# A change to a kernel

A Trainium2 kernel in Tile. Each change is traced through the code before it is run; then its result is given, and at the end why.

## The reference

~~~python
import numpy as np
import jax
import jax.numpy as jnp
def _softmax(x, axis=-1):
    return jax.nn.softmax(x, axis=axis)
def _gelu(x):
    return jax.nn.gelu(x, approximate=True)
def _silu(x):
    return jax.nn.silu(x)
def _sigmoid(x):
    return jax.nn.sigmoid(x)
def _layernorm(x, axis=-1, eps=1e-05):
    m = jnp.mean(x, axis=axis, keepdims=True)
    v = jnp.var(x, axis=axis, keepdims=True)
    return (x - m) / jnp.sqrt(v + eps)
def _scatter_add(tgt, idx, src, axis=0):
    return tgt.at[idx].add(src)
def _segment_sum(src, seg, n):
    return jax.ops.segment_sum(src, seg, n)
kernel_name = 'mk_gnn_resnorm_d1_gnn_r8_8e77fd'
def setup_inputs(seed: int=0):
    np.random.seed(seed)
    _w = jnp.asarray
    def _rec_inputs():
        import jax
        import jax.numpy as jnp
        _gk = jax.random.key(seed)
        x = -0.000202 + 1 * jax.random.normal(jax.random.fold_in(_gk, 1), (12500, 128), jnp.float32)
        _s = jax.random.randint(jax.random.fold_in(_gk, 2), (200000,), 0, 12500, jnp.int32)
        _d = jax.random.randint(jax.random.fold_in(_gk, 3), (200000,), 0, 12500, jnp.int32)
        _loop = jnp.arange(12500, dtype=jnp.int32)
        src = jnp.concatenate([_s, _d, _loop])
        dst = jnp.concatenate([_d, _s, _loop])
        _o = jnp.argsort(dst, stable=True)
        src = src[_o]
        dst = dst[_o]
        edge_attr_64 = -5.3897e-05 + 0.999841 * jax.random.normal(jax.random.fold_in(_gk, 11), (412500, 64), jnp.float32)
        return (x, src, dst, edge_attr_64)
    x, src, dst, edge_attr_64 = _rec_inputs()
    def _L0_gnn_setup():
        import jax, jax.numpy as jnp
        import numpy as np
        N, E, D, DE, H = (6250, 50000, 128, 64, 8)
        EPS = 1e-05
        SLOPE = 0.2
        key = jax.random.key(seed)
        ks = jax.random.split(key, 16)
        def lin(k, fan_in, fan_out):
            return (jax.random.normal(k, (fan_in, fan_out), jnp.float32) / np.sqrt(fan_in)).astype(jnp.float32)
        return {'node_features': jax.random.normal(ks[0], (N, D), jnp.float32), 'edge_features': jax.random.normal(ks[1], (E, DE), jnp.float32), 'Wn': lin(ks[2], D, D), 'bn': jnp.zeros((D,), jnp.float32), 'Wq': lin(ks[3], D, D), 'bq': jnp.zeros((D,), jnp.float32), 'Wk': lin(ks[4], D, D), 'bk': jnp.zeros((D,), jnp.float32), 'Wv': lin(ks[5], D, D), 'bv': jnp.zeros((D,), jnp.float32), 'We': lin(ks[6], DE, D), 'be': jnp.zeros((D,), jnp.float32), 'A1': lin(ks[7], 3 * D, D), 'b1': jnp.zeros((D,), jnp.float32), 'A2': lin(ks[8], D, H), 'b2': jnp.zeros((H,), jnp.float32), 'gamma': jnp.ones((D,), jnp.float32), 'beta': jnp.zeros((D,), jnp.float32), 'edge_index': jax.random.randint(ks[9], (2, E), 0, N, dtype=jnp.int32)}
    _L0_gnn_all = _L0_gnn_setup()
    _L0_gnn_in = {k: v for k, v in _L0_gnn_all.items() if k in ('Wn', 'bn', 'Wq', 'bq', 'Wk', 'bk', 'Wv', 'bv', 'We', 'be', 'A1', 'b1', 'A2', 'b2', 'gamma', 'beta')}
    del _L0_gnn_all
    return {'x': x, 'src': src, 'dst': dst, 'edge_attr_64': edge_attr_64, 'L0_gnn_Wn': _L0_gnn_in['Wn'], 'L0_gnn_bn': _L0_gnn_in['bn'], 'L0_gnn_Wq': _L0_gnn_in['Wq'], 'L0_gnn_bq': _L0_gnn_in['bq'], 'L0_gnn_Wk': _L0_gnn_in['Wk'], 'L0_gnn_bk': _L0_gnn_in['bk'], 'L0_gnn_Wv': _L0_gnn_in['Wv'], 'L0_gnn_bv': _L0_gnn_in['bv'], 'L0_gnn_We': _L0_gnn_in['We'], 'L0_gnn_be': _L0_gnn_in['be'], 'L0_gnn_A1': _L0_gnn_in['A1'], 'L0_gnn_b1': _L0_gnn_in['b1'], 'L0_gnn_A2': _L0_gnn_in['A2'], 'L0_gnn_b2': _L0_gnn_in['b2'], 'L0_gnn_gamma': _L0_gnn_in['gamma'], 'L0_gnn_beta': _L0_gnn_in['beta']}
def reference(x, src, dst, edge_attr_64, L0_gnn_Wn, L0_gnn_bn, L0_gnn_Wq, L0_gnn_bq, L0_gnn_Wk, L0_gnn_bk, L0_gnn_Wv, L0_gnn_bv, L0_gnn_We, L0_gnn_be, L0_gnn_A1, L0_gnn_b1, L0_gnn_A2, L0_gnn_b2, L0_gnn_gamma, L0_gnn_beta):
    import jax
    import jax.numpy as jnp
    def _L0_gnn_ref(node_features, edge_features, Wn, bn, Wq, bq, Wk, bk, Wv, bv, We, be, A1, b1, A2, b2, gamma, beta, edge_index):
        import jax, jax.numpy as jnp
        import numpy as np
        N, E, D, DE, H = (6250, 50000, 128, 64, 8)
        EPS = 1e-05
        SLOPE = 0.2
        num_nodes = node_features.shape[0]
        h = node_features @ Wn + bn
        q = node_features @ Wq + bq
        k = node_features @ Wk + bk
        v = node_features @ Wv + bv
        eh = edge_features @ We + be
        src, tgt = (edge_index[0], edge_index[1])
        attn_in = jnp.concatenate([q[src], k[tgt], eh], axis=-1)
        hmid = jax.nn.leaky_relu(attn_in @ A1 + b1, SLOPE)
        scores = jax.nn.leaky_relu(hmid @ A2 + b2, SLOPE)
        w = jax.nn.softmax(scores.mean(axis=-1), axis=0)
        out = jax.ops.segment_sum(w[:, None] * v[tgt], src, num_segments=num_nodes)
        y = h + out
        mu = y.mean(axis=-1, keepdims=True)
        var = y.var(axis=-1, keepdims=True)
        return gamma * (y - mu) / jnp.sqrt(var + EPS) + beta
    edge_index = jnp.stack([src, dst])
    x = _layernorm(x + _L0_gnn_ref(x, edge_attr_64, L0_gnn_Wn, L0_gnn_bn, L0_gnn_Wq, L0_gnn_bq, L0_gnn_Wk, L0_gnn_bk, L0_gnn_Wv, L0_gnn_bv, L0_gnn_We, L0_gnn_be, L0_gnn_A1, L0_gnn_b1, L0_gnn_A2, L0_gnn_b2, L0_gnn_gamma, L0_gnn_beta, edge_index), axis=-1)
    return x
_drawn_inputs = setup_inputs
def setup_inputs(seed=0):
    import zlib
    import numpy as np
    out = dict(_drawn_inputs(seed))
    spreads = {'L0_gnn_bn': (0.0, 0.1),
     'L0_gnn_bq': (0.0, 0.8),
     'L0_gnn_bk': (0.0, 0.8),
     'L0_gnn_bv': (0.0, 2.0),
     'L0_gnn_be': (0.0, 0.8),
     'L0_gnn_b1': (0.0, 0.8),
     'L0_gnn_b2': (0.0, 0.8),
     'L0_gnn_gamma': (1.0, 0.2),
     'L0_gnn_beta': (0.0, 0.1)}
    factors = {'edge_attr_64': 55.476,
     'L0_gnn_Wq': 64.0,
     'L0_gnn_Wk': 58.138,
     'L0_gnn_Wv': 64.0,
     'L0_gnn_We': 56.515,
     'L0_gnn_A1': 55.839,
     'L0_gnn_A2': 53.817}
    for name, (base, spread) in spreads.items():
        noise = np.random.default_rng([zlib.crc32(name.encode()), seed]).standard_normal(out[name].shape)
        drawn = base * np.exp(spread * noise) if base else spread * noise
        out[name] = jnp.asarray(drawn.astype(out[name].dtype))
    for name, factor in factors.items():
        out[name] = (out[name] * factor).astype(out[name].dtype)
    return out
~~~

## The kernel

This version passes the check below. Parts that the changes do not touch are left out, as marked.

~~~python
from contextlib import ExitStack
import numpy as np
import concourse.bass as bass
import concourse.tile as tile
from concourse import bass_isa, mybir
from concourse._compat import with_exitstack
from concourse.masks import make_identity
FP = mybir.dt.float32
# ... lines 9 to 14 stand in the diff
PSUM = bass.MemoryType.PSUM
DRAM = bass.MemoryType.DRAM
P = 128
D = 128
DE = 64
H = 8
EPS = 1e-5
SLOPE = 0.2
NB = 7
GT = 8
CG = 4
BLKS = 6
MORE = 2
ROWS = 3
# ... lines 29 to 35 stand in the diff
LATE = 3
# ... lines 37 to 42 stand in the diff
        cut = [groups * c // 403 for c in CUTS] + [groups]
        self.parts = list(zip(cut[:-1], cut[1:]))
        def means(g0, g1):
            return [
                (min(e, g1 * GT * P) - g0 * GT * P) * max(0, -(-(n - b) // nb)) / n
                for b in range(nb)
            ]
        self.tiles = [
            max(-(-int(np.ceil(m + 4.4 * m**0.5)) // P) for m in means(*part))
            for part in self.parts
        ]
        most = max(self.tiles)
        self.cap = most * P
        self.trash = GT * P
        self.rows = nb * self.cap + self.trash
        self.fill = [
            [min(most, -(-int(most * P - m + 4.5 * m**0.5) // P)) for m in means(*part)]
            for part in self.parts[:TABS]
        ]
        self.lo = [[(most - f) * P for f in fill] for fill in self.fill]
        self.gate = max(
            g for g in range(self.parts[0][1])
            if all(m + 4.5 * m**0.5 <= lo for m, lo in zip(means(0, g), self.lo[0]))
        )
    def bounds(self):
        out = []
        first = np.arange(self.nb + 1) * self.cap
        for p in range(NP):
# ... lines 71 to 77 left out
):
    nc = tc.nc
    nb = x.shape[1]
    rows = P * nb
    T = src.shape[1]
    G = T // GT
    HALF = GT * P // 2
    const = ctx.enter_context(tc.tile_pool(name="gconst", bufs=1))
    dram = ctx.enter_context(tc.tile_pool(name="gdram", bufs=1, space=DRAM))
    tq = dram.tile([rows, D], FP, name="tq")
    tk = dram.tile([rows, D], FP, name="tk")
    tv = dram.tile([rows, D], FP, name="tv")
    acc = [dram.tile([rows + P, D], FP, name=f"acc{r}") for r in range(R)]
    srcI = const.tile([P, T], I32)
    nc.sync.dma_start(out=srcI, in_=src)
    nc.vector.tensor_scalar(srcI, srcI, rows - 1, None, op0=ALU.min)
    dstI = const.tile([P, T], I32)
# ... lines 95 to 108 left out
    def row_bcast(ap, n, name):
        t = const.tile([P, n], FP, name=name)
        nc.scalar.dma_start(out=t, in_=ap.to_broadcast([P, n]))
# ... lines 112 to 118 left out
    with tc.tile_pool(name="gprep", bufs=1) as prep, tc.tile_pool(
        name="gnodes", bufs=3
    ) as nodes, tc.tile_pool(name="gpprep", bufs=1, space=PSUM) as pprep, tc.tile_pool(
        name="gpnode", bufs=4, space=PSUM
    ) as pnode:
# ... lines 124 to 137 left out
        for g in range(nb // NB):
            xt = nodes.tile([D, NB, P], FP)
            nc.sync.dma_start(out=xt, in_=xT[:, g * NB : (g + 1) * NB, :])
            ns = nodes.tile([P, 4, NB, D], FP)
            for j in range(NB):
                pn = pnode.tile([P, 4 * D], FP)
                nc.tensor.matmul(pn, xt[:, j, :], Wf, start=True, stop=True)
                nc.vector.tensor_add(
                    ns[:, :, j, :],
# ... lines 147 to 149 left out
            for s, t in enumerate((tq, tk, tv, acc[0][:rows, :])):
                nc.sync.dma_start(
                    out=t.rearrange("(p b) d -> p b d", p=P)[:, g * NB : (g + 1) * NB, :],
                    in_=ns[:, s, :, :],
# ... lines 154 to 164 left out
    with tc.tile_pool(name="gea", bufs=3) as eap, tc.tile_pool(
        name="ggath", bufs=3
    ) as gp, tc.tile_pool(name="ghid", bufs=4) as hp, tc.tile_pool(
        name="gph", bufs=5, space=PSUM
    ) as php, tc.tile_pool(name="gpsc", bufs=2, space=PSUM) as pscp:
        for c0 in range(0, G, CG):
            ng = min(CG, G - c0)
            nt = ng * GT
# ... lines 173 to 212 left out
    t0 = n_edges // P
# ... lines 214 to 231 left out
    with tc.tile_pool(name="gvg", bufs=3) as vp, tc.tile_pool(
        name="gsel", bufs=2 * GT + 2
    ) as sp, tc.tile_pool(name="gscr", bufs=2) as scrp, tc.tile_pool(
        name="gidx", bufs=3
    ) as ip, tc.tile_pool(name="gso", bufs=3) as op_, tc.tile_pool(
        name="gpT", bufs=4, space=PSUM
    ) as pTp, tc.tile_pool(name="gpo", bufs=4, space=PSUM) as pop:
# ... lines 239 to 295 left out
    with tc.tile_pool(name="gfin", bufs=2) as fp, tc.tile_pool(name="gst", bufs=4) as stp:
# ... lines 297 to 312 left out
def first_layer(nc, prep, pprep, WqT, WkT, WeT, Wv, Wn, A1, bq, bk, be, bv, bn, b1):
# ... lines 314 to 322 left out
    for i, b in enumerate((bq, bk, be)):
# ... lines 324 to 329 left out
    nc.sync.dma_start(out=bias[:, 2, :], in_=bv.to_broadcast([P, D]))
    nc.sync.dma_start(out=bias[:, 3, :], in_=bn.to_broadcast([P, D]))
    b1_b = prep.tile([P, D], FP)
    nc.sync.dma_start(out=b1_b, in_=b1.to_broadcast([P, D]))
# ... lines 334 to 344 left out
    for s in range(3):
        nc.tensor.matmul(
            pb, cols[:, s : s + 1].to_broadcast([D, P]), A1s[:, s, :],
# ... lines 348 to 351 left out
def two_norms(nc, fp, stp, y, xs, gamma_b, beta_b, eps, out, norms=None):
# ... lines 353 to 363 left out
    def normed(to, y, mv, rstd):
        if norms is not None:
            off = stp.tile([P, NB], FP)
            nc.vector.scalar_tensor_tensor(
                off, mv[:, :, 0], -1.0, rstd, op0=ALU.mult, op1=ALU.mult
            )
            for j in range(NB):
                norms.activation(
                    to[:, j, :], y[:, j, :], AF.Identity, bias=off[:, j : j + 1],
# ... lines 373 to 375 left out
        for j in range(NB):
            nc.vector.tensor_scalar(
                to[:, j, :], y[:, j, :], mv[:, j, 0:1], rstd[:, j : j + 1],
                op0=ALU.subtract, op1=ALU.mult,
            )
    def wide(b):
        return b.rearrange("p (o d) -> p o d", o=1).to_broadcast([P, NB, D])
# ... lines 383 to 391 left out
    ctx, tc, plan, flag, x, xT, src, dst, dst_g, bounds, xN, ea, WqT, WkT, WeT, Wv, Wn, A1, A2,
    bq, bk, be, bv, bn, b1, b2, gamma, beta, out,
):
    nc = tc.nc
    nb = plan.nb
    T = src.shape[1]
    G = T // GT
    NBK = nb + 1
# ... lines 400 to 406 stand in the diff
    atab = [dram.tile([P, nb, D], FP, name=f"atab{p}") for p in range(NP)]
    rtab = [dram.tile([plan.rows, WR], FP, name=f"rtab{k}") for k in range(TABS)]
    dtab = dram.tile([G, EG], U8, name="dtab")
    stab = dram.tile([G, 1], I32, name="stab")
    ident = const.tile([P, P], FP)
    make_identity(nc, ident)
    identB = const.tile([P, P], BF)
    nc.vector.tensor_copy(identB, ident)
    iotaE = const.tile([P, P, 4], BF)
    nc.gpsimd.iota(iotaE, pattern=[[1, P], [0, 4]], base=0, channel_multiplier=0,
                   allow_small_or_imprecise_dtypes=True)
    iotaP = const.tile([P, 1], FP)
    nc.gpsimd.iota(iotaP, pattern=[[0, 1]], base=0, channel_multiplier=1,
# ... lines 420 to 425 left out
    nc.vector.tensor_reduce(A2s[:, H : H + 1], A2s[:, :H], AX.X, ALU.add)
    for j, part in enumerate((1.0, -1.0)):
        nc.vector.tensor_scalar(
            A2s[:, H + 1 + j : H + 2 + j], A2s[:, H : H + 1], part * SLOPE / (1 - SLOPE), None,
            op0=ALU.mult,
# ... lines 431 to 435 left out
    nc.vector.tensor_reduce(b2_r[:, H : H + 1], b2_r[:, :H], AX.X, ALU.add)
    for j, part in enumerate((1.0, -1.0)):
        nc.vector.tensor_scalar(
            b2_r[:, H + 1 + j : H + 2 + j], b2_r[:, H : H + 1], part * SLOPE / (1 - SLOPE), None,
            op0=ALU.mult,
        )
    nc.vector.memset(b2_r[:, H : H + 1], 0.0)
    b2_d = dram.tile([32, 1], FP, name="b2_d")
# ... lines 444 to 460 left out
    zeros = dram.tile([P, fmax, WR], FP, name="zeros")
# ... lines 462 to 467 left out
    def fill(k, n):
        b, top = 0, plan.tiles[k]
        while b < nb:
# ... lines 471 to 474 left out
            if a < top:
                yield b, m, a, top - a
            b += m
    def fill_top(k, n):
        top, most = plan.tiles[k], plan.cap // P
        if top < most:
            for b in range(0, nb, n):
                yield b, min(n, nb - b), top, most - top
    def fill_piece(k, b, m, a, f, source=None):
        cap = plan.cap
        piece = nc.sync.dma_start(
# ... lines 486 to 490 left out
            .to_broadcast([P, m, f * WR]),
# ... lines 492 to 496 left out
    TM = max(min(2, WIDTH // t) * t for t in plan.tiles)
# ... lines 498 to 504 left out
    ng = nb // NB
# ... lines 506 to 511 left out
    def kv_biased(ns, j, pn):
        nc.vector.tensor_add(
            ns[:, j, :, :], pn[:, : 2 * D].rearrange("p (s d) -> p s d", s=2), bias_kv
# ... lines 515 to 517 left out
    with tc.tile_pool(name="prep", bufs=1) as prep, tc.tile_pool(
        name="pprep", bufs=1, space=PSUM
    ) as pprep, tc.tile_pool(name="pnode", bufs=4, space=PSUM) as pnode:
# ... lines 521 to 527 left out
        ns = prep.tile([P, NB, 2, D], FP, name="ns")
        for j in range(NB):
            kv_biased(ns, j, kv_product(xt, pnode, j))
        skv = prep.tile([P, NB, 3, 2, D], BF, name="skv")
        rest = ns
        for s in range(3):
            nc.vector.tensor_copy(skv[:, :, s, :, :], rest)
            if s < 2:
                less = prep.tile([P, NB, 2, D], FP, name=f"less{s}")
                nc.vector.tensor_tensor(less, rest, skv[:, :, s, :, :], op=ALU.subtract)
                rest = less
        nc.sync.dma_start(out=kv_rows(0), in_=skv.rearrange("p b s t d -> p (b s t d)"))
# ... lines 540 to 546 stand in the diff
    twin = const.tile([P, T], U8)
    start = const.tile([1, G], I32)
    chunks = [(0, min(CH, G))] + [
        (g, min(g + CH // 2, G)) for g in range(CH, G, CH // 2)
    ]
    mm = const.tile([P, 2, len(chunks)], FP)
    nc.vector.memset(mm, 0.0)
    def edges(tmp, c, size):
        g0, g1 = chunks[c]
        m = g1 - g0
        dI = tmp.tile([size, EG], I32, name="dI")
        nc.sync.dma_start(out=dI[:m, :], in_=dst_g[g0:g1, :])
        ts = slice(g0 * GT, g1 * GT)
        sI = tmp.tile([P, size * GT], I32, name="sI")
        nc.sync.dma_start(out=sI[:, : m * GT], in_=src[:, ts])
        yield
        first = tmp.tile([size, 1], FP, name="first")
        nc.vector.tensor_scalar(
            first[:m, :], dI[:m, 0:1], float(nb * P - SPAN - 1), 0.0,
# ... lines 566 to 570 left out
        dl = tmp.tile([size, EG], BF, name="dl")
        nc.vector.tensor_scalar(dl[:m, :], dI[:m, :], first[:m, :], None, op0=ALU.subtract)
        row = tmp.tile([size, 1], I32, name="row")
        nc.vector.tensor_scalar(row[:m, :], first[:m, :], 3.0, None, op0=ALU.mult)
        nc.sync.dma_start(out=stab[g0:g1, :], in_=row[:m, :])
        yield
        nc.vector.tensor_reduce(mm[:m, 0, c : c + 1], dl[:m, :], AX.X, ALU.max)
        yield
        nc.vector.tensor_reduce(mm[:m, 1, c : c + 1], dl[:m, :], AX.X, ALU.min)
        nc.sync.dma_start(out=start[:, g0:g1], in_=stab[g0:g1, :].rearrange("g o -> o g"))
        yield
        q = tmp.tile([P, size * GT], FP, name="q")
        qm, sm = q[:, : m * GT], sI[:, : m * GT]
        nc.vector.tensor_scalar(
            qm, sm, 1.0 / nb, 0.5 / nb - 0.5, op0=ALU.mult, op1=ALU.add
        )
        nc.vector.tensor_scalar(qm, qm, 1.5 * 2.0**23, None, op0=ALU.add)
        nc.vector.tensor_scalar(qm, qm, 1.5 * 2.0**23, None, op0=ALU.subtract)
        yield
        nc.vector.tensor_copy(srcl[:, ts], qm)
        pad = tmp.tile([P, size * GT], FP, name="pad")
        nc.vector.tensor_scalar(
            pad[:, : m * GT], sm, nb * P - 0.5, float(nb), op0=ALU.is_gt, op1=ALU.mult
        )
        yield
        nc.vector.scalar_tensor_tensor(qm, qm, -float(nb), sm, op0=ALU.mult, op1=ALU.add)
# ... lines 597 to 599 left out
        tw = tmp.tile([P, size * GT], BF, name="tw")
        nc.vector.memset(tw, 0.0)
        tg = tw[:, : m * GT].rearrange("p (g t) -> p g t", t=GT)
        for d in range(1, GT):
            if d % 2:
                yield
            same = tmp.tile([P, size, GT], BF, name="same")
            nc.vector.tensor_tensor(
                same[:, :m, d:], bg[:, :, d:], bg[:, :, : GT - d], op=ALU.is_equal
# ... lines 609 to 611 left out
    with tc.tile_pool(name="tmp", bufs=1) as tmp:
        for _ in edges(tmp, 0, CH):
            pass
    def spans():
        lim = const.tile([P, 2], FP)
        for i, (op, most) in enumerate(((ALU.max, SPAN - 1.0), (ALU.min, 0.0))):
            nc.vector.tensor_reduce(lim[:, i : i + 1], mm[:, i, :], AX.X, op)
            sign = 1.0 if op == ALU.max else -1.0
            nc.vector.tensor_scalar(
                bad[:, i : i + 1], lim[:, i : i + 1], sign, -sign * most, op0=ALU.mult, op1=ALU.add
            )
    node = const.tile([P, 1], FP)
    nc.vector.tensor_scalar(node, iotaP, 1.0 / 3, -1.0 / 3, op0=ALU.mult, op1=ALU.add)
    nc.vector.tensor_scalar(node, node, 1.5 * 2.0**23, None, op0=ALU.add)
    nc.vector.tensor_scalar(node, node, 1.5 * 2.0**23, None, op0=ALU.subtract)
    spare = const.tile([P, 1], FP)
    nc.vector.tensor_scalar(
        spare, node, SPAN - 0.5, -512.0, op0=ALU.is_gt, op1=ALU.mult
    )
    nc.vector.tensor_add(node, node, spare)
    above = const.tile([P, P], BF)
# ... lines 633 to 637 left out
    rest = const.tile([P, P], BF)
    nc.vector.tensor_scalar(rest, above, -1.0, 1.0, op0=ALU.mult, op1=ALU.add)
    making = ctx.enter_context(ExitStack())
    def far(name, bufs, **k):
        return making.enter_context(tc.tile_pool(name=name, bufs=bufs, side="right", **k))
# ... lines 643 to 652 left out
    qp = pool("qs", 3)
    slp = pool("sl", 7)
    rowp = pool("row", 2)
    op_ = pool("oht", 3)
# ... lines 657 to 681 left out
    def make(p):
# ... lines 683 to 712 left out
        def onehots(g):
            if g >= G:
                return
            oh = lp.tile([P, 2, NBK, 4], BF)
# ... lines 717 to 731 left out
            for r in (slice(0, 3),) if g + 1 < G or first else (slice(0, 2), slice(2, 3)):
                to = wide[:, r, : 3 * P]
                cols = slice(3 * P * r.start, min(3 * P * r.stop, ids.shape[1]))
                if r.start:
                    to = to[:, :, : cols.stop - cols.start]
# ... lines 737 to 857 left out
        for g in range(g0, g1):
            yield
# ... lines 860 to 865 left out
            yield
            evacuate(g, 0, pk)
            yield
            before(g + 1)
            yield
            pk = rows(g, 2)
            masked(g + 1)
            yield
# ... lines 874 to 878 left out
            yield
        if p == NP - 1:
            ended()
    units = []
    for p, t in enumerate(plan.tiles):
        wide = max(1, min(2, WIDTH // t))
        units += [
            (p, list(range(b, min(b + wide, nb))), t) for b in range(0, nb, wide)
        ]
    NU = len(units)
# ... lines 889 to 896 left out
    def spare_buffer(i):
        j = i - (NU - sum(p == NP - 1 for p, _, _ in units))
        return int(j >= 0 and j % (BLKS + MORE) % (BLKS // MORE + 1) == BLKS // MORE)
    def lags(p, nk):
        L, e = 2 * nk, 1
        turn = 11 if nk > 3 else 12
        if p == NP - 1:
            return last_lags(nk)
        f = L + 4 + 3 * e
        return dict(
# ... lines 907 to 910 left out
            select=f + 1 + e, weigh=f + 3 + e, add=f + 5 + e, total=f + 4 + e + L,
            store=f + 7 + e + L,
        )
    def last_lags(nk):
        L, e = 2 * nk, int(nk > 3)
        turn, f = 12 + e, L + 6 + e
        return dict(
# ... lines 918 to 920 left out
            old=f - 1, lowered=f + 6 + e, select=f + 1 + e, weigh=f + 3 + e, add=f + 5 + e,
            total=f + 4 + e + L, store=f + 7 + e + L,
        )
    def sums_of(bp):
        plans, s0, first, free, done, starts, ends = [], 19, None, ([], []), [], {}, {}
        for p, bs, t in units:
            nt = len(bs) * t
            nk = -(-nt // 4)
            o = lags(p, nk)
            if plans:
                s0 += plans[-1][4]["every"]
            mine = free[spare_buffer(len(plans))]
# ... lines 933 to 935 left out
            s0 = max(s0, load_at + lead - 1)
            if first is not None:
                s0 = max(s0, first - o["maxima"])
            if len(done) > 1:
                s0 = max(s0, done[-2] + 1 - o["heads"])
            load_at = max(load_at, s0 - lead)
            mine.append(s0 + o["total"] - 1)
            done.append(s0 + o["total"])
            first = s0 + o["maxima"] + 2 * nk
            starts.setdefault(p, load_at)
            ends[p] = load_at
            plans.append((nt, nk, s0, load_at, o))
# ... lines 948 to 950 left out
        def load(i):
            p, bs, t = units[i]
            cap, n, m = plan.cap, plans[i][0], len(bs)
            rt = (late["blk"] if spare_buffer(i) else bp).tile([P, TM, WR], FP, name="rt")
            nc.sync.dma_start(
                out=rt[:, :n, :].rearrange("p (u t) w -> p u (t w)", u=m),
                in_=rtab[p % TABS][bs[0] * cap : (bs[0] + m) * cap, :]
                .rearrange("(u c) w -> u c w", u=m)[:, : t * P, :]
                .rearrange("u (p t) w -> p u (t w)", p=P),
            )
# ... lines 961 to 967 stand in the diff
            )
            state[i]["qs"] = qs
        def sources(i):
            st, nt = state[i], plans[i][0]
            st["sl"] = slp.tile([P, TM], BF, name="sl")
            p, bs, t = units[i]
            nc.vector.scalar_tensor_tensor(
                st["sl"][:, :nt], masks[p][:, bs[0] * t : (bs[-1] + 1) * t], -1e30,
                st["rt"][:, :nt, 2 * D], op0=ALU.mult, op1=ALU.add,
            )
        def turn(i):
            st, nt = state[i], plans[i][0]
            st["pT"] = late.get("turn", pscp).tile([P, 4 * P], FP, name="psc")
            nc.tensor.matmul(
                st["pT"][:nt, :P], st["sl"][:, :nt], identB, start=True, stop=True
            )
        def turned(i):
            st, nt = state[i], plans[i][0]
            st["slT"] = scp.tile([TM, P], U8, name="slT")
            nc.vector.tensor_scalar(
                st["slT"][:nt, :], st.pop("pT")[:nt, :P], 0.0, None, op0=ALU.max
            )
        def put(i):
            st, nt = state[i], plans[i][0]
            st["row"] = srow.tile([TM, P], U8, name="row")
            nc.sync.dma_start(out=st["row"][:nt, :], in_=st.pop("slT")[:nt, :])
        def spread(i):
            st, nt = state[i], plans[i][0]
            st["rowB"] = late.get("row", rowp).tile([P, TM * P], U8, name="rowB")
            nc.sync.dma_start(
                out=st["rowB"][:, : nt * P],
                in_=st.pop("row")[:nt, :].rearrange("t e -> (t e)")[None, :]
                .to_broadcast([P, nt * P]),
# ... lines 1001 to 1010 stand in the diff
            oh = st["oh"].pop(k)
            turns[0] += 1
            ph = (late["ph"] if late and turns[0] % 4 > 1 else php).tile(
                [D, 4 * P], FP, name="ph"
            )
            for j in range(n):
                nc.tensor.matmul(
                    ph[:, j * P : (j + 1) * P], st["rt"][:, t0 + j, :D], ident,
                    is_transpose=True, start=(j == 0), stop=False,
                )
            t, j0 = units[i][2], t0
# ... lines 1022 to 1031 stand in the diff
                st["hm"][t0 - c] = hp.tile([D, TM * P], FP, name="hm")
            st["ph", k] = ph
        def sloped(i, t0, c, n, k):
            hm = state[i]["hm"][t0 - c][:, c * P : (c + n) * P]
            nc.scalar.activation(hm, state[i]["ph", k][:, : n * P], AF.Copy, scale=SLOPE)
        def leaky(i, t0, c, n, k):
            hm, ph = state[i]["hm"][t0 - c][:, c * P : (c + n) * P], state[i].pop(("ph", k))
            nc.vector.tensor_tensor(hm, ph[:, : n * P], hm, op=ALU.max)
        def slices(m):
            sw = -(-m // 4)
            return sw, [(j, min(sw, m - j)) for j in range(0, m, sw)]
        def scores(i, t0, m):
# ... lines 1044 to 1047 left out
            for q, (j, n) in enumerate(sl):
# ... lines 1049 to 1052 left out
            full = sum(n == sw for _, n in sl)
            st["z"] = psc, [(0, 32 * full, sw)] + [
                (32 * q, 32 * q + 32, n) for q, (_, n) in enumerate(sl) if q >= full
            ]
        def above_zero(i):
            st = state[i]
            psc, pieces = st["z"]
            st["z"] = z = zp_.tile([P, 4 * P], FP, name="z")
            for p0, p1, n in pieces:
# ... lines 1062 to 1064 left out
        def heads(i, t0, m):
# ... lines 1066 to 1070 left out
            for j in range(sw):
                nv = sum(n > j for _, n in sl)
# ... lines 1073 to 1077 left out
        def maxima(i):
            st, nt = state[i], plans[i][0]
            st["S"] = scp.tile([P, TM], FP, name="S")
            nc.vector.scalar_tensor_tensor(
                st["S"][:, :nt], st["sl"][:, :nt], 0.0, st["psS"][:, :nt],
                op0=ALU.min, op1=ALU.add,
            )
            st["mx"] = scp.tile([P, 1], FP, name="mx")
            nc.vector.tensor_reduce(st["mx"], st["S"][:, :nt], AX.X, ALU.max)
        def maximum(i):
            st = state[i]
            psS = st["psS"]
            nc.tensor.matmul(
                psS[:, :P], st.pop("mx").to_broadcast([P, P]), ident, start=True, stop=True
            )
        def reference(i):
# ... lines 1094 to 1096 left out
            nc.vector.tensor_reduce(m1, psS[:, :P], AX.X, ALU.max)
            nc.vector.scalar_tensor_tensor(
                ref[:, u : u + 1], m1, -1.0 / H, ref[:, last[0] : last[0] + 1],
                op0=ALU.mult, op1=ALU.min,
            )
            last[0] = u
        def weights(i):
            st, nt, u = state[i], plans[i][0], i
            st["w"] = scp.tile([P, TM], FP, name="w")
            nc.scalar.activation(
                st["w"][:, :nt], st.pop("S")[:, :nt], AF.Exp, bias=ref[:, u : u + 1],
                scale=1.0 / H, accum_out=sums[:, u : u + 1],
            )
        def select(i, t0, n):
            st = state[i]
            ohs = selp.tile([P, P, 4], BF, name="ohs")
            nc.vector.tensor_tensor(
                ohs[:, :, :n], iotaE[:, :, :n],
                st["sl"][:, t0 : t0 + n].rearrange("p (o t) -> p o t", o=1)
                .to_broadcast([P, P, n]),
                op=ALU.is_equal,
# ... lines 1118 to 1128 left out
        def before_it(i):
            p, bs, _ = units[i]
            if p:
                old = oldp.tile([P, 2, D], FP, name="old")
                nc.sync.dma_start(out=old[:, : len(bs), :], in_=atab[p - 1][:, bs[0] : bs[-1] + 1, :])
                state[i]["old"] = old
        def lowered(i):
            p, bs, _ = units[i]
            here, m = refs[:, bs[0] : bs[-1] + 1], len(bs)
# ... lines 1138 to 1142 left out
            nc.scalar.activation(here, ref[:, i : i + 1].to_broadcast([P, m]), AF.Copy)
        def add(i, t0, n):
            st, t = state[i], units[i][2]
# ... lines 1146 to 1152 left out
        def total(i):
            st, (p, bs, _) = state[i], units[i]
            m, psS = len(bs), st.pop("psS")
# ... lines 1156 to 1161 left out
            old, by = st.pop("old"), st.pop("by")
            for u in range(m):
                nc.vector.scalar_tensor_tensor(
                    st["part"][:, u, :], old[:, u, :], by[:, u : u + 1],
                    psS[:, (1 + u) * P : (2 + u) * P], op0=ALU.mult, op1=ALU.add,
                )
        def store(i):
            p, bs, _ = units[i]
# ... lines 1170 to 1175 stand in the diff
            do(s0 + o["turn"], turn, i)
            do(s0 + o["turned"], turned, i)
# ... lines 1178 to 1186 stand in the diff
                do(s + o["leaky"], leaky, i, c, c, n, k, late=1)
            do(s0 + o["scores"], scores, i, 0, nt)
            do(s0 + o["above"], above_zero, i)
            do(s0 + o["heads"], heads, i, 0, nt)
            do(s0 + o["maxima"], maxima, i)
            do(s0 + o["maximum"], maximum, i, late=1)
            do(s0 + o["reference"], reference, i)
            do(s0 + o["weights"], weights, i)
            do(s0 + o["old"], before_it, i)
            do(s0 + o["lowered"], lowered, i)
            for j, t0 in enumerate(range(0, nt, 4)):
                n = min(4, nt - t0)
                do(s0 + o["select"] + 2 * j, select, i, t0, n)
                do(s0 + o["weigh"] + 2 * j, weigh, i, t0, n)
                do(s0 + o["add"] + 2 * j, add, i, t0, n)
            do(s0 + o["total"], total, i)
            do(s0 + o["store"], store, i)
        tail = plans[NU - sum(p == NP - 1 for p, _, _ in units)][3]
        closing(bp, do, tail, s0 + o["weights"], s0 + o["store"])
        order = lambda at: [(fn, args) for _, fn, args in sorted(at, key=lambda x: x[0])]
        return [order(steps.get(s, [])) for s in range(max(steps) + 1)], [
            max(starts[p] - HOLD, ends[p - 1] + 1) if p else 0 for p in range(NP)
        ]
    def closing(bp, do, s0, s1, s2):
        gb = {}
        def wide(b):
            return b.rearrange("p (o d) -> p o d", o=1).to_broadcast([P, NB, D])
        def three(b, k):
            return b[:, k * NB * D : (k + 1) * NB * D].rearrange("p (b d) -> p b d", d=D)
        def rows_x(g):
# ... lines 1217 to 1219 left out
            nc.sync.dma_start(out=t[:, NB * D : NB * D + D], in_=beta.to_broadcast([P, D]))
# ... lines 1221 to 1226 left out
        def load_gamma():
            gb["gamma"] = late["gamma"].tile([P, D], FP, name="gamma")
            nc.sync.dma_start(out=gb["gamma"], in_=gamma.to_broadcast([P, D]))
        for g in range(ng):
            do(s0 + 24 + 12 * g, rows_x, g)
            do(s0 + 30 + 12 * g, moved, g)
            do(s0 + 34 + 12 * g, put_x, g)
        do(s0 + 30, load_gamma)
# ... lines 1235 to 1242 left out
        def whole():
            gb["zp"] = scp.tile([P, 1], FP, name="zp")
            nc.vector.tensor_mul(gb["zz"], sums, gb["fac"])
            nc.vector.tensor_reduce(gb["zp"], gb["zz"], AX.X, ALU.add)
# ... lines 1247 to 1254 left out
        def scaled_all():
            nc.vector.tensor_scalar(gb["facs"], gb["facs"], gb["rs"], None, op0=ALU.mult)
        def checked(k):
            if k == 0:
                gb["bd"] = scp.tile([P, 1], FP, name="bd")
                nc.vector.tensor_reduce(gb["bd"], bad, AX.X, ALU.max)
# ... lines 1261 to 1264 left out
            else:
                b1x = scp.tile([1, 1], FP, name="b1x")
                nc.vector.tensor_reduce(b1x, gb["pm"][0:1, P : 2 * P], AX.X, ALU.max)
# ... lines 1268 to 1277 left out
        def fetch(st):
            bl = st["bl"]
            rt = bp.tile([P, TM, WR], FP, name="rt").rearrange("p t w -> p (t w)")
            for k, (name, of) in enumerate((("hs", htab), ("part", atab[NP - 1]), ("xs", xtab))):
# ... lines 1282 to 1295 left out
        def diagonals(st):
            t = late["end"].tile([P, 2, 2, WR], FP, name="rec").rearrange("p a b w -> p (a b w)")
            st["dg"] = three(t, 0)
            nc.gpsimd.tensor_mul(
                st["dg"], wide(ident),
                gb["facs"][:, st["bl"]].rearrange("p (b o) -> p b o", o=1)
                .to_broadcast([P, NB, D]),
# ... lines 1303 to 1322 left out
        def stats(st, k):
# ... lines 1324 to 1328 left out
            for n, name in enumerate(("sum", "dif", "rstd", "off")):
# ... lines 1330 to 1332 left out
        def spread(st, k):
# ... lines 1334 to 1336 left out
            nc.vector.scalar_tensor_tensor(dif, dif, 0.25, dif, op0=ALU.mult, op1=ALU.mult)
            nc.vector.tensor_add(st["sum", k], s6[:, :, 1], s6[:, :, 4])
            nc.vector.scalar_tensor_tensor(
                rstd, rstd, 1.0 / D, dif, op0=ALU.mult, op1=ALU.add
# ... lines 1341 to 1343 left out
        def scales(st, k):
            nc.vector.reciprocal(st["rstd", k], st["rstd", k])
            nc.vector.scalar_tensor_tensor(
                st["off", k], st["sum", k], -0.5, st["rstd", k], op0=ALU.mult, op1=ALU.mult
            )
        def normed(st, to, k):
            for j in range(NB):
                nc.scalar.activation(
                    st[to][:, j, :], st["y", k][j], AF.Identity, bias=st["off", k][:, j : j + 1],
# ... lines 1353 to 1356 left out
        groups = [dict(bl=slice(g * NB, (g + 1) * NB)) for g in range(ng)]
        def at(s, t, fn, *args):
            if 0 <= t < ng:
                do(s, fn, groups[t], *args)
        first = s1 + 8
        for t in range(-2, ng + 3):
            s = first + t
            at(s, t + 2, fetch)
            at(s, t + 1, diagonals)
            at(s, t - 1, gained)
            at(s, t + 1, joined)
            at(s, t - 1, added)
            at(s, t, stats, 1)
            at(s, t - 3, scales, 2)
            at(s, t - 3, normed, "o", 2)
            at(s, t, spread, 1)
            at(s, t, root, 1)
            at(s, t - 2, stats, 2)
            at(s, t, scales, 1)
            at(s, t - 2, spread, 2)
            at(s, t, normed, "n1", 1)
            at(s, t - 2, root, 2)
            at(s, t - 3, leave)
    tab_pool = ctx.enter_context(ExitStack())
    xp, np_, tmp = (
        tab_pool.enter_context(tc.tile_pool(name=name, bufs=bufs))
        for name, bufs in (("xq", 2), ("nq", 1), ("eq", 1))
# ... lines 1384 to 1393 stand in the diff
                rest = less
                yield
    def tables():
        jobs = [(True, c) for c in range(1, ng)] + [(False, g) for g in range(ng)]
        xts = {}
        def load_x(i):
            if i < len(jobs):
                kv, g = jobs[i]
# ... lines 1402 to 1406 left out
        yield
        for i, (kv, g) in enumerate(jobs):
            load_x(i + 1)
            xt = xts.pop(i)
            ns = np_.tile([P, NB, 2, D], FP, name=f"ns{i % 2}")
            w, bias = (Wkv, bias_kv) if kv else (Wqh, bias_qh)
            for j in range(NB + 1):
# ... lines 1414 to 1420 left out
                if j:
                    nc.vector.tensor_tensor(
                        ns[:, j - 1, :, :].rearrange("p s d -> p (s d)"), before[:, : 2 * D],
                        bias.rearrange("p s d -> p (s d)"), op=ALU.add,
                    )
                yield
            sp = np_.tile([P, NB, 3, 2, D], BF, name="sp")
            if kv:
                yield from parts3([sp[:, :, s, :, :] for s in range(3)], ns, 2)
                nc.sync.dma_start(
                    out=kv_rows(g), in_=sp.rearrange("p b s t d -> p (b s t d)")
# ... lines 1432 to 1441 stand in the diff
                    out=qtab[:, bl, :], in_=sq.rearrange("p b s o d -> p b (s o d)")
                )
            yield
    def later():
        for c in range(1, len(chunks)):
            yield from edges(tmp, c, CH // 2)
            yield
    def covered():
        most = np_.tile([1, G], FP, name="most")
        g = 0
        while g < G:
            h = g
            while h < G and ready.get(h, ng) == ready.get(g, ng):
                h += 1
            nc.vector.memset(most[:, g:h], float(3 * NB * P * ready.get(g, ng) - P))
            g = h
        nc.vector.tensor_tensor(most, start, most, op=ALU.subtract)
        nc.vector.tensor_reduce(bad[0:1, 2 + 2 * NP : 3 + 2 * NP], most, AX.X, ALU.max)
    with tc.manual_schedule():
        done = 0
        for p in range(NP + 1):
            a = make(p) if p < NP else iter(())
            na = 6 * (plan.parts[p][1] - plan.parts[p][0]) if p < NP else 0
            if p == 1:
                steps, starts = sums_of(pool("blk", BLKS))
            if p == NP:
# ... lines 1468 to 1475 left out
            until = 0 if p == 0 else starts[p] if p < NP else len(steps)
            n0 = na * 9 // 10
            fills = []
            if p == 0:
                i0 = 0
                for k, i1 in enumerate((6 * plan.gate - 12, n0)):
                    pieces = list(fill(k, 2))
                    fills += [
                        (i0 + (i1 - i0) * j // len(pieces), (k, *piece))
                        for j, piece in enumerate(pieces)
                    ]
                    i0 = i1
            if 0 < p <= TABS:
                pieces = list(fill_top(p - 1, 2))
                fills = [
                    (na // 8 + na * j // (2 * len(pieces)), (p - 1, *piece, zeros))
                    for j, piece in enumerate(pieces)
                ]
            fills = fills[::-1]
            tabs, made, nt = tables() if p == 0 else iter(()), 0, 1 + (2 * ng - 1) * (NB + 7)
            more, sent, ne = later() if p == 0 else iter(()), 0, 11 * (len(chunks) - 1)
            for i, _ in enumerate(a):
                while fills and fills[-1][0] <= i:
                    fill_piece(*fills.pop()[1])
                while made < nt and made * n0 < i * nt:
# ... lines 1501 to 1513 left out
            for _ in tabs:
                pass
            for _ in more:
# ... lines 1517 to 1521 left out
def kernel_body(tc, n, n_edges, x, xT, src, dst, dst_g, bounds, xN, *rest):
    nc = tc.nc
    plan = Plan(n, n_edges, x.shape[1], src.shape[1] // GT)
    with tc.tile_pool(name="flag", bufs=1) as fpool:
        flag = fpool.tile([1, 1], I32)
# ... lines 1527 to 1532 left out
def kernel(**inputs):
    import concourse.bacc as bacc
    from concourse.bass_utils import run_bass_kernel_spmd as run
# ... lines 1536 to 1538 left out
    nb = -(-n // (P * NB)) * NB
# ... lines 1540 to 1584 left out
~~~

## The check

Each version is built for the chip and then run in the instruction-level simulator with its race detector on. The run must end, and the outputs must be finite and agree with the reference within bounds. A version can fail by a data race, a semaphore race, a deadlock, NaN or inf, wrong values, a read of memory that it has not written, or a refusal by the build. The simulator fills memory that was never written with NaN and refuses most reads of bytes that still belong to an earlier tile. Tile gives a tile its slot at its first write; tiles of one tag take their slots in the order in which the code first writes them, while other ready work may be reordered; a deadlock over slots is found when the kernel is built.

## Change 1, to the kernel above

~~~diff
--- before.py
+++ after.py
@@ -9,6 +9,7 @@
 BF = mybir.dt.bfloat16
 I32 = mybir.dt.int32
 U8 = mybir.dt.uint8
+HF = mybir.dt.float16
 AF = mybir.ActivationFunctionType
 ALU = mybir.AluOpType
 AX = mybir.AxisListType
@@ -29,7 +30,7 @@
 XA = 3
 SPAN = 42
 NP = 6
-CUTS = 0, 73, 146, 219, 281, 343
+CUTS = 0, 62, 135, 208, 281, 343
 TABS = 2
 WIDTH = 14
 HOLD = 7
@@ -37,6 +38,7 @@
 R = 4
 WR = 260
 CH = 104
+UP = 4096.0
 class Plan:
     def __init__(self, n, e, nb, groups):
         self.n, self.e, self.nb, self.groups = n, e, nb, groups
@@ -400,7 +402,7 @@
     EG = GT * P
     const = ctx.enter_context(tc.tile_pool(name="const", bufs=1))
     dram = ctx.enter_context(tc.tile_pool(name="dram", bufs=1, space=DRAM))
-    qtab = dram.tile([P, nb, 3 * D], BF, name="qtab")
+    qtab = dram.tile([P, nb, 2 * D], HF, name="qtab")
     kvtab = dram.tile([nb * P, 6 * D], BF, name="kvtab")
     htab = dram.tile([P, nb, D], FP, name="htab")
     xtab = dram.tile([P, nb, D], FP, name="xtab")
@@ -540,7 +542,8 @@
         nc.vector.tensor_copy(WeS, We_)
         for to, of in ((Wqh, W), (bias_qh, bias)):
             nc.vector.tensor_copy(to, of[:, 0:4:3, :])
-    bad = const.tile([P, 4 + 2 * NP], FP)
+            nc.vector.tensor_scalar(to[:, 0, :], to[:, 0, :], UP, None, op0=ALU.mult)
+    bad = const.tile([P, 4 + 2 * NP + 2 * ng], FP)
     nc.vector.memset(bad, -1.0)
     blk = const.tile([P, T], BF)
     srcl = const.tile([P, T], U8)
@@ -961,7 +964,7 @@
             state[i] = dict(rt=rt, hm={}, oh={}, sel={})
         def load_q(i):
             bs = units[i][1]
-            qs = qp.tile([P, 2, 3, D], BF, name="qs")
+            qs = qp.tile([P, 2, 2, D], HF, name="qs")
             nc.sync.dma_start(
                 out=qs[:, : len(bs), :, :].rearrange("p b s d -> p b (s d)"),
                 in_=qtab[:, bs[0] : bs[-1] + 1, :],
@@ -1001,10 +1004,10 @@
             )
         def onehot(i, t0, n, k):
             st = state[i]
-            st["oh"][k] = op_.tile([P, 4 * P], BF, name="ohT")
+            st["oh"][k] = op_.tile([P, 4 * P], HF, name="ohT")
             nc.vector.tensor_scalar(
-                st["oh"][k][:, : n * P], st["rowB"][:, t0 * P : (t0 + n) * P], iotaP, None,
-                op0=ALU.is_equal,
+                st["oh"][k][:, : n * P], st["rowB"][:, t0 * P : (t0 + n) * P], iotaP, 1 / UP,
+                op0=ALU.is_equal, op1=ALU.mult,
             )
         def hidden(i, t0, c, n, k):
             st = state[i]
@@ -1022,10 +1025,10 @@
             while j0 < t0 + n:
                 j1 = min(t0 + n, (j0 // t + 1) * t)
                 cols = slice((j0 - t0) * P, (j1 - t0) * P)
-                for s in range(3):
+                for s in range(2):
                     nc.tensor.matmul(
                         ph[:, cols], st["qs"][:, j0 // t, s, :], oh[:, cols], start=False,
-                        stop=(s == 2 and j1 == t0 + n),
+                        stop=(s == 1 and j1 == t0 + n),
                     )
                 j0 = j1
             if c == 0:
@@ -1170,6 +1173,12 @@
             nc.sync.dma_start(
                 out=atab[p][:, bs[0] : bs[-1] + 1, :], in_=state.pop(i)["part"][:, : len(bs), :]
             )
+        def pieces(i):
+            _, bs, t = units[i]
+            per_block = [u * t + c for u in range(len(bs)) for c in range(0, t, 4)]
+            nt, nk = plans[i][:2]
+            at = (per_block if len(per_block) == nk else list(range(0, nt, 4))) + [nt]
+            return list(zip(at[:-1], at[1:]))
         for i, (nt, nk, s0, load_at, o) in enumerate(plans):
             do(load_at, load, i)
             do(s0 + o["sources"], sources, i)
@@ -1178,9 +1187,8 @@
             do(s0 + o["turned"], put, i)
             do(s0 + o["spread"], spread, i)
             do(s0 + o["q"], load_q, i)
-            for k in range(nk):
-                c = 4 * k
-                n, s = min(4, nt - c), s0 + 2 * k
+            for k, (c, c1) in enumerate(pieces(i)):
+                n, s = c1 - c, s0 + 2 * k
                 do(s + o["onehot"], onehot, i, c, n, k)
                 do(s, hidden, i, c, c, n, k)
                 do(s + o["sloped"], sloped, i, c, c, n, k, late=1)
@@ -1384,10 +1392,11 @@
     )
     empties(np_)
     def parts3(to, rest, half):
-        for s in range(3):
+        most = len(to) - 1
+        for s in range(most + 1):
             nc.scalar.activation(to[s], rest, AF.Copy)
             yield
-            if s < 2:
+            if s < most:
                 less = np_.tile([P, NB, 2, D], FP, name=f"less{s}")
                 less = less[:, :, :half, :]
                 nc.vector.tensor_tensor(less, rest, to[s], op=ALU.subtract)
@@ -1432,10 +1441,15 @@
                 )
                 made_rows[0] = g + 1
             else:
-                sq = sp.rearrange("p b s t d -> p (b s t d)")[:, : NB * 3 * D].rearrange(
-                    "p (b s o d) -> p b s o d", b=NB, s=3, o=1
-                )
-                yield from parts3([sq[:, :, s, :, :] for s in range(3)], ns[:, :, 0:1, :], 1)
+                sq = np_.tile([P, NB, 2, 1, D], HF, name="sq")
+                for k, op in enumerate((ALU.max, ALU.min)):
+                    c = 4 + 2 * NP + 2 * g + k
+                    nc.vector.tensor_reduce(bad[:, c : c + 1], ns[:, :, 0, :], AX.XY, op)
+                    nc.vector.tensor_scalar(
+                        bad[:, c : c + 1], bad[:, c : c + 1], 1.0 - 2 * k, -65000.0,
+                        op0=ALU.mult, op1=ALU.add,
+                    )
+                yield from parts3([sq[:, :, s, :, :] for s in range(2)], ns[:, :, 0:1, :], 1)
                 bl = slice(g * NB, (g + 1) * NB)
                 nc.sync.dma_start(out=htab[:, bl, :], in_=ns[:, :, 1, :])
                 nc.sync.dma_start(
~~~

### Trace

1. The diff in order.
   - `HF` names float16.
   - `CUTS` moves three cuts, so part lengths become 62, 73, 73, 73, 62, 60 groups.
   - `UP = 4096.0` is added.
   - `qtab` becomes `[P, nb, 2 * D]` in HF.
   - The q half of `Wqh` and `bias_qh` is multiplied by `UP`.
   - `bad` grows by `2 * ng` columns.
   - `qs` becomes `[P, 2, 2, D]` HF.
   - `ohT` becomes HF and holds 1/4096 instead of 1.
   - `hidden` runs two q matmuls instead of three.
   - `pieces` replaces the fixed cut by four.
   - `parts3` takes its length from `to`.
   - The q job of `tables` gets its own `sq` tile and writes two `bad` columns per group.

2. Cuts. With n = 12500 and NB = 7, nb = 98; e = 412500 gives 403 groups, so the cuts are used unscaled. A 73-group part has mean 74752 * 128/12500 = 765.5 per block; 765.5 + 4.4 * 27.7 = 887, which is 7 tiles. A 62-group part has mean 650, bound 762, which is 6 tiles. `tiles` goes from 7,7,7,6,6,6 to 6,7,7,7,6,6; `most` stays 7 and `cap` 896, so `rtab` keeps its shape.

3. Does part 2, which reuses `rtab[0]` with 7 tiles, read rows that part 0 never filled? Part 0 now has `top` = 6, so `fill` covers from `lo` = (7 - 3) * 128 = 512 up to tile 6 only. Tile 6 is covered by `fill_top(p - 1, 2)` at p = 1: `if top < most` yields 49 pieces `(b, 2, 6, 1)`, which use `zeros` as source. This path was idle before. Its DMA body is partly left out; the printed rows cover the gap before `make(2)`.

4. Gate. `m + 4.5 * m**0.5 <= 512` gives m near 420, g near 40. The first fill series ends at 6 * 40 - 12 = 228, below `n0` = 372 * 9 // 10 = 334. Both ranges stay positive.

5. `pieces`. For two blocks with t = 7: `nt` = 14, `nk` = 4, `per_block` = [0, 4, 7, 11], so pieces are (0,4), (4,7), (7,11), (11,14). For t = 6: `nt` = 12, `nk` = 3, `per_block` has four entries, so [0, 4, 8] is used. nb is even, so both cases end at `nt`. The trip at c = 0 still creates `hm`; `t0 - c` is 0 on every trip, and `sloped` and `leaky` use the same c and n. No hidden column is skipped or repeated.

6. `hidden`'s PSUM group. The transposes begin with `start=(j == 0)`, and the q matmuls add with `start=False`. For piece (4,8) at t = 6 the loop covers 4..6 and then 6..8; `stop` falls on s = 1 of the second. At most 512 fp32 columns are written, one bank. Both q operands are HF, so the operand types match. 1/4096 is 2^-12, a normal float16 number, and it cancels `UP` exactly.

7. `bad` indices. ng = 14 and NP = 6: columns 16 to 43 are written in a tile of 44 columns. Existing use reaches column 3 + 2 * NP = 15. The reductions over `ns[:, :, 0, :]` are fp32 and follow the write of `ns`. The second column becomes -min - 65000, so either sign of excess makes `bad` positive. These checks are legal in index and sense.

8. Space and job length. `sq` takes 7 * 2 * 128 * 2 = 3584 bytes, and three `qs` slots give back 512 bytes each. The total cannot be formed. In the q job `sp` is named but never written, so it takes no slot. A q job now yields 12 times instead of the 14 that `nt` assumes (`NB + 7`). Lines 1501 to 1513, which advance `tabs`, are left out, so an early end of that generator is not judged.

9. Does q times 4096 fit float16? The HF write is `nc.scalar.activation(to[s], rest, AF.Copy)`, with `rest` = `ns[:, :, 0:1, :]`. The limit set by the code is 65000, so unscaled q after A1 must stay below 65000 / 4096 = 15.9.

10. Actual size. The reference multiplies `L0_gnn_Wq` by 64, so `x @ Wq` has spread about 64 (x has spread 1, Wq entries 64 / sqrt(128)). A1 entries have spread 55.839 / sqrt(384) = 2.85. The q block of A1 sums 128 terms: 64 * 2.85 * 11.3 is about 2060. Times 4096 that is 8.4 million, over a hundred times the largest float16, 65504. Nearly every element is out of range. The old three bf16 parts had fp32's exponent range and held 2060 without trouble. Host lines that pass the weights are left out; no printed line divides the weights down.

11. What follows. `to[0]` becomes plus or minus inf in float16. `less = rest - to[0]` is then an infinity of the other sign, and so is `to[1]`. In `hidden`, `oh` holds zeros for every non-matching node, and inf * 0 is NaN, so the columns of `ph` become NaN. `sloped`, `leaky`, scores, `maxima` and `weights` all take NaN on.

12. Does the `bad` guard prevent it? The columns of step 7 come from fp32 `ns` and are correctly positive. `checked` reads `bad` only in the closing, while `store_q`'s data is already written and used by all units. The guard can choose the slower layer afterwards; it does not keep inf out of `qtab` or NaN out of `ph`. How `flag` is used is in left-out lines, and what the conversion does at overflow the Trainium skill does not say. If the result is replaced, a finite output is still possible.

    Correction to the name above: the q data leaves through the DMA with `out=qtab[:, bl, :]`; there is no `store_q`.

13. Weighing. Shapes, indices, PSUM group, pieces and fill rows hold on the printed lines. The float16 overflow is met on every schedule with these inputs, in the first q job, long before the flag is examined. The forecast is inf in the q table and NaN in the hidden layer as the first failure. The main uncertainty is whether the flagged fallback replaces everything and nonfinite intermediates are tolerated.

Verdict before the run: it produces NaN or inf (chance of passing: 33 in 100).

### Result

The version produced NaN or inf.

~~~text
NonfiniteError: sq_3254 has 113953 nonfinite elements, 99.359130859375%
~~~

## Trying a fix

Steps 9 to 11 found it. The message's 113953 nonfinite elements of `sq` are 99.36 percent of 128 * 7 * 128, one part of the tile. That share fits q of spread near 2000 times `UP` = 4096. A far smaller power of two is needed.

~~~diff
--- before.py
+++ after.py
@@ -39,5 +39,5 @@
 WR = 260
 CH = 104
-UP = 4096.0
+UP = 2.0
 class Plan:
     def __init__(self, n, e, nb, groups):
~~~

Spread 2000 with about 1.6 million values gives a largest q near 13000, so 26000 after scaling, below both 65504 and the guard's 65000. The factor 1/2 in `ohT` cancels it exactly. Two float16 parts keep about 22 bits, an error near 0.0005 against edge terms near 100000. The remaining risk is a second fault later on, such as the newly used `fill_top` path or the new pieces. Chance of passing: 85 in 100.

The patched version passed the check.

The pass confirms that with `UP = 2.0` every float16 write stays finite on these inputs. It also shows that two parts are accurate enough, provided that `flag` did not replace their result, which neither the printed lines nor the run shows. The version was not run on a chip. The patch cures the fault by a fixed scale: the guard now trips for unscaled q near 32500. Given up is most of the lift that 4096 gave small low parts. The "largest q near 13000" is an estimate that no run printed.

## Why change 1 failed

The rule is arithmetic: float16 ends at 65504, so the largest |q| times a fixed `UP` must not exceed that at `nc.scalar.activation(to[s], rest, AF.Copy)`. The code's own guard asks for a little more, at most 65000. Before the change that copy wrote three bf16 parts, whose exponent range is that of fp32, and no scale was applied; the range protected these lines.

The trace in hindsight. Step 10 decided it: its product is some 129 times 65504.

Step 13 is false in "inf in the q table and NaN in the hidden layer as the first failure": the message names `sq`, before its DMA to `qtab`, and reports no hidden layer. The NaN chain of step 11 was not run.

The first result settles step 12's doubt: the checker stops on a nonfinite intermediate, whatever the later guard would choose. Steps 3, 8, 10 and 12 touched left-out lines. The failing share bears out step 10's reading that the host does not shrink the weights, and the patched version passed with only the scale altered, so the pieces, the cuts and the `fill_top` path passed the check as well.

To carry over. When a table moves from bf16 parts to float16 with a fixed scale, estimate the largest stored value from the input factors, not only its spread, and compare it with 65504 at the first narrowing write; a guard read only later does not keep that write finite.
